# A change to a kernel

A Trainium2 kernel in raw Bass. Each change is traced through the code before it is run; then its result is given, and at the end why.

## The inputs

The reference program's inputs, by name, type and shape:

~~~text
x: float32 [32, 64, 512]
ctx_4096: float32 [32, 64, 512]
pos_BxS2: int32 [32, 64]
mask_BxSxS2_ik0: int32 [32, 64, 64]
L0_xattn_Wq: float32 [512, 4096]
L0_xattn_Wk: float32 [512, 1024]
L0_xattn_Wv: float32 [512, 1024]
L0_xattn_Wo: float32 [4096, 512]
L0_ffn_kernel: float32 [512, 512]
L0_ffn_bias: float32 [512]
~~~

## The kernel

This version passes the check below. Parts that the changes do not touch are left out, as marked.

~~~python
from contextlib import ExitStack
import numpy as np
import concourse.bass as bass
from concourse import mybir
F32 = mybir.dt.float32
F32R = mybir.dt.float32r
BF16 = mybir.dt.bfloat16
FP16 = mybir.dt.float16
I32 = mybir.dt.int32
U32 = mybir.dt.uint32
U8 = mybir.dt.uint8
ALU = mybir.AluOpType
ACT = mybir.ActivationFunctionType
AX = mybir.AxisListType
HALVES = 2
GROUPS = 8
CHUNKS = 2
STEPS = HALVES * GROUPS * CHUNKS
PAIRS = 4 * STEPS
HALF = 8 * GROUPS
RING = 2
WO_RING = 6
PROJ = 3
SCALE = float(1.0 / np.sqrt(np.float32(128.0)))
FIRST = -4
END = PAIRS + 13
ROWS = slice(0, 64), slice(64, 128)
X_AT = {-2: 4, -1: 5, 0: 6, 1: 7} | {HALF - 4 + t: 8 + t for t in range(8)}
ROPE_AT = {t: 4 + t for t in range(4)} | {HALF - 4 + t: 8 + t for t in range(8)}
FFN_AT = {HALF + 4 + t: t for t in range(8)} | {PAIRS + 2 + t: 8 + t for t in range(8)}
def is_last(n):
    return n > PAIRS + 1 and n in FFN_AT
def v_tile(n):
    s, t = (n - 3) // 4, (n - 3) % 4
    return (s, t) if 0 <= s < STEPS and (s // 2) % 2 == 0 else None
def v_count(s, t):
    return 4 * (2 * (s // 4) + s % 2) + t + 1
def x_place(T):
    return 16 * (T // 8) + T % 8 // 4, T % 4
def quant_parts(n):
    return [divmod(3 * (n - 10) + r, 17) for r in range(3) if n >= 10 and 3 * (n - 10) + r < 17 * 8]
# ... lines 42 to 58 left out
STREAM = weight_stream()
PLACE = {w[1:]: i for i, w in enumerate(STREAM)}
def streamed(n, early):
    return [i for i, w in enumerate(STREAM) if w[0] == n and (w[1] == "o" and w[3] >= 2) == early]
def lo_on_dve(i):
    _, kind, a, _ = STREAM[i]
    return kind == "c" and a < 2 or kind == "v" and a < 2
def lo_count(i):
    return sum(lo_on_dve(j) == lo_on_dve(i) for j in range(i + 1))
def kind_count(i):
    return sum(STREAM[j][1] == STREAM[i][1] for j in range(i + 1))
# ... lines 70 to 90 left out
BANKS = bank_uses()
BANK = {use: i % PROJ for i, use in enumerate(BANKS)}
BEFORE = {use: BANKS[i - PROJ] if i >= PROJ else None for i, use in enumerate(BANKS)}
def tiles(s):
    return [8 * (s // 16) + 4 * (s % 2) + t for t in range(4)]
def build(nc, x, ctxT, pos, mask, wq, wk, wv, wo, fkT, fbias, table, eye, out):
    ctx = ExitStack()
    with ctx:
        def sb(name, shape, dt):
            return ctx.enter_context(nc.sbuf_tensor(name, shape, dt))
        def pb(name, shape):
            return ctx.enter_context(nc.psum_tensor(name, shape, F32))
        def sem(name):
            return ctx.enter_context(nc.semaphore(name))
        XH, XL = sb("XH", [128, 4, 1024], F32R), sb("XL", [128, 4, 1024], F32R)
        CH, CL = sb("CH", [128, 4, 1024], F32R), sb("CL", [128, 4, 1024], F32R)
        acc = sb("acc", [128, 8, 512], F32)
        COS, SIN = sb("COS", [128, 1024], F32), sb("SIN", [128, 1024], F32)
        qT = sb("qT", [128, 2, 8, 4, 64], F32)
        kT = sb("kT", [128, 2, 512], F32)
        VS, PS = sb("VS", [128, 2, 8, 256], F32R), sb("PS", [128, 2, 256], F32R)
        QH, QL = sb("QH", [128, 4, 4, 128], F32R), sb("QL", [128, 4, 4, 128], F32R)
        KH, KL = sb("KH", [128, 4, 128], F32R), sb("KL", [128, 4, 128], F32R)
        UH, UL = sb("UH", [128, 4, 256], F32R), sb("UL", [128, 4, 256], F32R)
        OH, OL = sb("OH", [128, WO_RING, 512], F32R), sb("OL", [128, WO_RING, 512], F32R)
        raw = sb("raw", [128, RING, 512], F32)
        rawx, rawm = sb("rawx", [128, 512], F32), sb("rawm", [128, 512], F32)
        AH, AL = sb("AH", [128, 2, 4, 128], F32R), sb("AL", [128, 2, 4, 128], F32R)
        t2 = sb("t2", [128, 512], F32)
        PL = sb("PL", [128, 2, 256], F32R)
        sm = sb("sm", [128, 2, 256], F32)
# ... lines 122 to 124 left out
        F = sb("F", [128, 1024], FP16)
        FH, FL = (F[:, 512 * i:512 * i + 512].rearrange("p (k t) -> p k t", k=4) for i in range(2))
# ... lines 127 to 131 left out
        amax, pw = tiny[:, 44:60], tiny[:, 60:76]
        proj = pb("proj", [128, PROJ, 512])
        pS = pb("pS", [128, 512])
        pT = pb("pT", [128, 512])
        pV = pb("pV", [128, 2, 512])
        pO = pb("pO", [128, 512])
        d_pos, d_eye, d_fk = sem("d_pos"), sem("d_eye"), sem("d_fk")
        d_x = [sem(f"d_x{j}") for j in range(8)]
        d_out = [sem(f"d_out{j}") for j in range(8)]
        d_raw = [sem(f"d_raw{j}") for j in range(RING)]
        d_rawx, d_rawm = sem("d_rawx"), sem("d_rawm")
        d_cs = [sem(f"d_cs{j}") for j in range(8)]
        e_xt, e_ct, e_qp, e_kp, e_vp = sem("e_xt"), sem("e_ct"), sem("e_qp"), sem("e_kp"), sem("e_vp")
        e_qk, e_pt, e_pv, e_op = sem("e_qk"), sem("e_pt"), sem("e_pv"), sem("e_op")
        e_ft, e_fm, e_wt = sem("e_ft"), sem("e_fm"), sem("e_wt")
        a_hi, a_xh, a_cs, a_sc, a_ex = sem("a_hi"), sem("a_xh"), sem("a_cs"), sem("a_sc"), sem("a_ex")
        a_ph, a_px, a_ah, a_vh, a_fh, a_w4 = (sem("a_ph"), sem("a_px"), sem("a_ah"), sem("a_vh"), sem("a_fh"),
                                              sem("a_w4"))
        v_const, v_idx, v_stat, v_xn, v_fn = sem("v_const"), sem("v_idx"), sem("v_stat"), sem("v_xn"), sem("v_fn")
        v_lo, v_xl, v_qc, v_qs, v_kc, v_ks = sem("v_lo"), sem("v_xl"), sem("v_qc"), sem("v_qs"), sem("v_kc"), sem("v_ks")
        v_sm, v_mx, v_ri, v_pn, v_pl, v_al = sem("v_sm"), sem("v_mx"), sem("v_ri"), sem("v_pn"), sem("v_pl"), sem("v_al")
        v_vl, v_ac, v_mk, v_fl, v_fa, v_q = sem("v_vl"), sem("v_ac"), sem("v_mk"), sem("v_fl"), sem("v_fa"), sem("v_q")
        g_lo, g_qr, g_kr, g_rs, g_fb = sem("g_lo"), sem("g_qr"), sem("g_kr"), sem("g_rs"), sem("g_fb")
        def freed(use):
            kind, i = use
            return {"x": (v_xl, i + 1), "q": (v_qs, i + 1), "k": (v_ks, i + 1), "v": (v_vl, i + 1),
                    "f": (v_fl, i + 1), "m": (v_fa, i + 1), "w": (a_w4, i + 1)}[kind]
        def lo_made(i):
            return (v_lo if lo_on_dve(i) else g_lo), lo_count(i)
        def weight(kind, a, b):
            k4 = lambda r: r.rearrange("p (k d) -> p k d", k=4)
            g = a % GROUPS
            if kind == "q":
                return QH[:, b], QL[:, b], wq[4 * g + b], k4
            if kind == "k":
                return KH[:, :, :], KL[:, :, :], wk[g], k4
            if kind == "v":
                c = slice(128 * (a % 2), 128 * (a % 2) + 128)
                return UH[:, :, c], UL[:, :, c], wv[g], k4
            if kind == "o":
                r = (4 * a + b) % WO_RING
                return OH[:, r], OL[:, r], wo[4 * g + b], lambda v: v
            c = slice(512 * (a % 2) + 128 * b, 512 * (a % 2) + 128 * b + 128)
            return CH[:, :, c], CL[:, :, c], ctxT[8 * (a // 16) + 4 * (a % 2) + b], k4
        def x_norm(T):
            if T < 4:
                return qT[:, 0].rearrange("p a h t -> p (a h t)")[:, 512 * T:512 * T + 512]
            if T < 6:
                return qT[:, 1].rearrange("p a h t -> p (a h t)")[:, 512 * T - 1024:512 * T - 512]
            return rawx[:, :]
        def x_source(T):
            return acc[:, T, :] if T < 8 else rawx[:, :]
        def cs_rows(T):
            if T < 2:
                return sm[:, T]
            if T < 4:
                return t2[:, 256 * T - 512:256 * T - 256]
            if T < 8:
                return qT[:, 1].rearrange("p a h t -> p (a h t)")[:, 256 * T - 1024:256 * T - 768]
            return F[:, 512 * (T % 2):512 * (T % 2) + 512].bitcast(F32)
        def cs_turned(T):
            where = (pS, pT, pO, pV[:, 0])[T] if T < 4 else pS
            return where[:, 256:512].rearrange("p (k t) -> p k t", k=2)
        def ln_place(T):
            if T is not None and T < 4:
                return amax[:, 2 * T:2 * T + 2], amax[:, 8 + T:9 + T], amax[:, 12 + T:13 + T]
            return mv0, ve0, rs0
# ... lines 199 to 204 left out
        LN = {use: i for i, use in enumerate(ln_order)}
# ... lines 206 to 212 left out
        RAWM = {use: i for i, use in enumerate(rawm_order)}
        RAWM_LOADED, filled = {}, 0
        for use in rawm_order:
            filled += 32 if use[0] == "mask" else 16
            RAWM_LOADED[use] = filled
        def rawm_freed(use):
            i = RAWM[use]
            if not i:
                return None
            kind, j = rawm_order[i - 1]
            return {"mask": (v_mk, j + 1), "fk": (v_q, 20 * j + 20), "bias": (g_fb, j + 1)}[kind]
        def mask_at(n):
            return n - 1 if 0 <= n - 1 < 8 else n - (HALF - 2) + 8 if 0 <= n - (HALF - 2) < 8 else None
        block = ctx.enter_context(nc.Block())
        @block.sync
        def _(sp):
            def load_stream(n, early):
                for i in streamed(n, early):
                    _, kind, a, b = STREAM[i]
                    _, _, src, view = weight(kind, a, b)
                    if i >= RING:
                        s, v = lo_made(i - RING)
                        sp.wait_ge(s, v)
                    sp.dma_start(view(raw[:, i % RING, :]), src).then_inc(d_raw[i % RING], 16)
            def load_bias(f):
                s, v = rawm_freed(("bias", f))
                sp.wait_ge(s, v)
                sp.dma_start(rawm[:, :], fbias).then_inc(d_rawm, 16)
            def store(f):
                sp.wait_ge(v_fa, f + 1)
                sp.dma_start(out[f], acc[:, f % 8, :]).then_inc(d_out[f % 8], 16)
            sp.dma_start(idx.bitcast(I32), pos).then_inc(d_pos, 16)
# ... lines 245 to 249 left out
            for n in range(FIRST, END):
                if is_last(n):
                    load_bias(FFN_AT[n])
                if n in X_AT and X_AT[n] >= 8:
                    T = X_AT[n]
# ... lines 255 to 263 left out
                if m is not None:
                    before = rawm_freed(("mask", m))
                    if before:
                        sp.wait_ge(*before)
                    for i in range(2):
                        sp.dma_start(rawm[64 * i:64 * i + 64, 0:128].rearrange("q (b k) -> q b k", b=2).bitcast(I32),
# ... lines 270 to 291 left out
        @block.tensor
        def _(pe):
            def three(dst, left, right):
                last = len(left) - 1
                for k, ((lh, ll), (rh, rl)) in enumerate(zip(left, right)):
                    pe.matmul(dst, lh, rh, start=k == 0, stop=False)
                    pe.matmul(dst, lh, rl, start=False, stop=False)
                    made = pe.matmul(dst, ll, rh, start=False, stop=k == last)
                return made
            def bank(use):
                before = BEFORE[use]
                if before:
                    s, v = freed(before)
                    pe.wait_ge(s, v)
                return BANK[use]
            def turn(b, src, n):
                for k in range(n):
                    made = pe.transpose(proj[:, b, 128 * k:128 * k + 128], src[:, 128 * k:128 * k + 128], ident[:, :])
                return made
            def turn_x(T):
                b = bank(("x", T))
                pe.wait_ge(v_xn, T + 1)
                turn(b, x_norm(T), 4).then_inc(e_xt, 1)
            def turn_f(f):
                b = bank(("f", f))
                pe.wait_ge(v_fn, f + 1)
                turn(b, rawx, 4).then_inc(e_ft, 1)
            def turn_rope(T):
                v = cs_turned(T)
                pe.wait_ge(d_cs[T % 8], 16 * (T // 8) + 16)
                if T in ROPE_AT.values():
                    n = next(n for n in ROPE_AT if ROPE_AT[n] == T)
                    if n - 5 >= 0:
                        pe.wait_ge(a_sc, n - 4)
                    pe.wait_ge(a_cs, 2 * T)
                for k in range(2):
                    made = pe.transpose(v[:, k], cs_rows(T)[:, 128 * k:128 * k + 128], ident[:, :])
                made.then_inc(e_ct, 1)
            def ffn(f):
                b = bank(("m", f))
                pe.wait_ge(v_fl, f + 1)
                if f == 0:
                    pe.wait_ge(a_w4, 8)
                for k in range(4):
                    pe.matmul(proj[:, b, :], FH[:, k], W4[:, k], start=k == 0, stop=False)
                    made = pe.matmul(proj[:, b, :], FL[:, k], W4[:, k], start=False, stop=k == 3)
                made.then_inc(e_fm, 1)
            def project_q(n):
                s, h = n // 4, n % 4
                b = bank(("q", n))
                c = slice(512 * (s % 2), 512 * (s % 2) + 512)
                pe.wait_ge(*lo_made(PLACE["q", s // 2, h]))
                if h == 0 and s % 16 < 2:
                    pe.wait_ge(v_xl, tiles(s)[3] + 1)
                three(proj[:, b, :], [(QH[:, h, k], QL[:, h, k]) for k in range(4)],
                      [(XH[:, k, c], XL[:, k, c]) for k in range(4)]).then_inc(e_qp, 1)
            def project_k(s):
                b = bank(("k", s))
                c = slice(512 * (s % 2), 512 * (s % 2) + 512)
                pe.wait_ge(*lo_made(PLACE["k", s // 2, 0]))
                if s % 16 < 2:
                    for t in range(4):
                        pe.wait_ge(*lo_made(PLACE["c", s, t]))
                three(proj[:, b, :], [(KH[:, k], KL[:, k]) for k in range(4)],
                      [(CH[:, k, c], CL[:, k, c]) for k in range(4)]).then_inc(e_kp, 1)
            def project_v(s, t):
                j = 4 * (s % 2) + t
                c = slice(128 * j, 128 * j + 128)
                b = bank(("v", v_count(s, t) - 1))
                for G in (s // 2, s // 2 + 1):
                    pe.wait_ge(*lo_made(PLACE["v", G, 0]))
                pe.wait_ge(*lo_made(PLACE["c", s - s % 16 + s % 2, t]))
                three(proj[:, b, 0:256], [(CH[:, k, c], CL[:, k, c]) for k in range(4)],
                      [(UH[:, k, :], UL[:, k, :]) for k in range(4)]).then_inc(e_vp, 1)
            def scores(m):
                s, p = m // 4, m % 4
                pe.wait_ge(g_qr, 4 * s + 4)
                pe.wait_ge(g_kr, s + 1)
                if m:
                    pe.wait_ge(a_sc, m)
                if m + 4 in ROPE_AT:
                    pe.wait_ge(a_cs, 2 * ROPE_AT[m + 4] + 2)
                for hp in range(2):
                    for b in range(2):
                        made = pe.matmul(pS[:, 128 * hp + 64 * b:128 * hp + 64 * b + 64],
                                         qT[:, s % 2, 2 * p + b, 2 * hp:2 * hp + 2, :].rearrange("p h t -> p (h t)"),
                                         kT[:, s % 2, 128 * p + 64 * b:128 * p + 64 * b + 64], start=True, stop=True)
                made.then_inc(e_qk, 1)
            def turn_p(m):
                pe.wait_ge(v_pn, m + 1)
                if m:
                    pe.wait_ge(v_pl, 2 * m)
                for hp in range(2):
                    made = pe.transpose(pT[:, 128 * hp:128 * hp + 128], sm[:, m % 2, 128 * hp:128 * hp + 128],
                                        ident[:, :])
                made.then_inc(e_pt, 1)
            def values(m):
                s, p = m // 4, m % 4
                G = s // 2
# ... lines 391 to 395 left out
                pe.wait_ge(a_px, 2 * m + 2)
                pe.wait_ge(v_vl, v_count(s - 2 * (G % 2), p))
                if m:
                    pe.wait_ge(v_al, m)
                for b in range(2):
                    pe.matmul(pV[:, b, 0:256], VS[:, b, j, c], PS[:, b, :], start=True, stop=False)
                    made = pe.matmul(pV[:, b, 0:256], VS[:, b, j, c], PL[:, b, :], start=False, stop=True)
                made.then_inc(e_pv, 1)
            def project_o(m):
                G = m // 8
# ... lines 406 to 417 left out
                for h in range(4):
                    pe.wait_ge(*lo_made(PLACE["o", G, h]))
                    made = pe.matmul(pO[:, :], AH[:, m % 2, h], OL[:, rs[h]], start=False, stop=h == 3)
                made.then_inc(e_op, 1)
            pe.wait_ge(d_eye, 16)
            for T in range(4):
# ... lines 424 to 462 left out
        def _(act):
            def high(n, early):
                for i in streamed(n, early):
                    _, kind, a, b = STREAM[i]
                    hi, _, _, view = weight(kind, a, b)
                    act.wait_ge(d_raw[i % RING], 16 * (i // RING) + 16)
                    if kind == "q" and a:
                        act.wait_ge(e_qp, 4 * (2 * a - 1) + b + 1)
                    if kind == "k" and a:
                        act.wait_ge(e_kp, 2 * a)
                    if kind == "v" and a - a % 2:
                        act.wait_ge(e_vp, v_count(2 * (a - a % 2) - 3, 3))
                    if kind == "o" and 4 * a + b >= WO_RING:
                        act.wait_ge(e_op, 8 * ((4 * a + b - WO_RING) // 4) + 8)
                    if kind == "c" and a >= 16:
                        act.wait_ge(e_kp, a - 1)
                        act.wait_ge(e_vp, v_count(a - 4, 3))
                    act.copy(hi, view(raw[:, i % RING, :])).then_inc(a_hi, 1)
            def x_high(T):
                s, _ = x_place(T)
                c = slice(128 * (T % 8), 128 * (T % 8) + 128)
                act.wait_ge(e_xt, T + 1)
                if s >= 16:
                    act.wait_ge(e_qp, 4 * (s - 2) + 4)
                act.copy(XH[:, :, c], proj[:, BANK["x", T], :].rearrange("p (k t) -> p k t", k=4)).then_inc(a_xh, 1)
            def f_high(f):
                act.wait_ge(e_ft, f + 1)
                if f:
                    act.wait_ge(e_fm, f)
                else:
                    act.wait_ge(e_ct, 16)
                act.copy(FH[:, :, :], proj[:, BANK["f", f], :].rearrange("p (k t) -> p k t", k=4)).then_inc(a_fh, 1)
            def rope(T):
                s, _ = x_place(T)
                c = slice(128 * (T % 8), 128 * (T % 8) + 128)
                act.wait_ge(e_ct, T + 1)
                if s >= 16:
                    act.wait_ge(v_qs, 4 * (s - 2) + 4)
                    act.wait_ge(v_ks, s - 1)
                act.copy(COS[:, c], cs_turned(T)[:, 0, :]).then_inc(a_cs, 1)
                act.copy(SIN[:, c], cs_turned(T)[:, 1, :]).then_inc(a_cs, 1)
            for T in range(4):
                x_high(T)
                if T == 0:
                    high(FIRST - 1, False)
            for T in range(4):
                rope(T)
            for n in range(FIRST, END):
                m = n - 5
                high(n, True)
                if 0 <= m < PAIRS:
                    act.wait_ge(e_qk, m + 1)
                    if m >= 2:
                        act.wait_ge(e_pt, m - 1)
                    act.mul(sm[:, m % 2, :], pS[:, 0:256], SCALE).then_inc(a_sc, 1)
                if 0 <= m - 1 < PAIRS:
                    act.wait_ge(e_pt, m)
                    if m - 1:
                        act.wait_ge(e_pv, m - 1)
                    for i in range(2):
                        act.copy(PS[ROWS[i], i, :], pT[ROWS[i], 0:256]).then_inc(a_ph, 1)
                    for i in range(2):
                        act.wait_ge(a_ph, 2 * (m - 1) + i + 1)
                        act.copy(PS[ROWS[1 - i], i, :], PS[ROWS[i], i, :].bitcast(F32)).then_inc(a_px, 1)
                if 0 <= m - 2 < PAIRS:
                    act.wait_ge(e_pv, m - 1)
                    if m - 2 >= 2:
                        act.wait_ge(e_op, m - 3)
                    act.copy(AH[:, m % 2].rearrange("p h (b t) -> p b h t", b=2),
                             pV[:, :, 0:256].rearrange("p b (h t) -> p b h t", h=4)).then_inc(a_ah, 1)
                if 0 <= m < PAIRS:
                    v4 = sm[:, m % 2, :].rearrange("p (a k) -> p a k", a=4)
                    act.wait_ge(v_mx, m + 1)
                    if m:
                        act.wait_ge(v_ri, m)
                    for a in range(4):
                        made = act.activation(v4[:, a], v4[:, a], ACT.Exp, bias=nmx[:, a:a + 1],
                                              accum_out=rsum[:, a:a + 1])
                    made.then_inc(a_ex, 1)
                if is_last(n):
                    f_high(FFN_AT[n])
                high(n, False)
                if n in ROPE_AT:
                    rope(ROPE_AT[n])
                if v_tile(n):
                    s, t = v_tile(n)
                    v = v_count(s, t)
                    b = BANK["v", v - 1]
                    act.wait_ge(e_vp, v)
                    if s >= 2:
                        act.wait_ge(e_pv, 4 * (s - 2) + t + 1)
                    for i in range(2):
                        act.copy(VS[ROWS[i], i, 4 * (s % 2) + t, :], proj[ROWS[i], b, 0:256]).then_inc(a_vh, 1)
                for i, c in quant_parts(n):
                    if c == 16:
                        d = slice(128 * (i // 2), 128 * (i // 2) + 128)
                        act.wait_ge(e_wt, i + 1)
                        act.copy(W4[:, 2 * (i % 2):2 * (i % 2) + 2, d],
                                 proj[:, BANK["w", i], 0:256].rearrange("p (k t) -> p k t", k=2)).then_inc(a_w4, 1)
                if n in X_AT:
                    x_high(X_AT[n])
# ... lines 564 to 566 left out
        def _(dve):
            def statistics(kind, i):
                at = LN[kind, i]
                mv, ve, _ = ln_place(i if kind == "x" else None)
                src, factor = (x_source(i), 1.0) if kind == "x" else (acc[:, i % 8, :], 1024.0)
                if kind == "x":
                    if i < 8:
                        dve.wait_ge(d_x[i], 16)
                    else:
                        dve.wait_ge(d_rawx, 16 * (i - 7))
                else:
                    dve.wait_ge(v_ac, HALF * (i // 8) + 56 + i % 8 + 1)
                dve.bn_stats(st6, src).then_inc(v_stat, 1)
                dve.wait_ge(v_stat, 3 * at + 1)
                dve.bn_aggr(mv, st6).then_inc(v_stat, 1)
                dve.wait_ge(v_stat, 3 * at + 2)
                dve.tensor_scalar(ve, mv[:, 1:2], 1e-5, 1.0 / factor ** 2, ALU.add, ALU.mult).then_inc(v_stat, 1)
            def normalise(kind, i):
                at = LN[kind, i]
                mv, _, rs = ln_place(i if kind == "x" else None)
                dve.wait_ge(g_rs, at + 1)
                if kind == "x":
                    if i == 7:
                        dve.wait_ge(e_xt, 7)
                    dve.tensor_scalar(x_norm(i), x_source(i), mv[:, 0:1], rs, ALU.subtract, ALU.mult).then_inc(v_xn, 1)
                    return
                if i % 8 == 0:
                    dve.wait_ge(e_xt, 16)
                if i:
                    dve.wait_ge(e_ft, i)
                dve.tensor_scalar(rawx[:, :], acc[:, i % 8, :], mv[:, 0:1], rs, ALU.subtract, ALU.mult).then_inc(v_fn, 1)
            def x_low(T):
                c = slice(128 * (T % 8), 128 * (T % 8) + 128)
                dve.wait_ge(a_xh, T + 1)
                dve.tensor_tensor(XL[:, :, c], proj[:, BANK["x", T], :].rearrange("p (k t) -> p k t", k=4),
                                  XH[:, :, c].bitcast(F32), ALU.subtract).then_inc(v_xl, 1)
            def f_low(f):
                dve.wait_ge(a_fh, f + 1)
                dve.tensor_tensor(FL[:, :, :], proj[:, BANK["f", f], :].rearrange("p (k t) -> p k t", k=4),
                                  FH[:, :, :], ALU.subtract).then_inc(v_fl, 1)
            def ffn_add(f):
                dve.wait_ge(e_fm, f + 1)
                dve.wait_ge(g_fb, f + 1)
                dve.tensor_tensor(acc[:, f % 8, :], proj[:, BANK["m", f], :], acc[:, f % 8, :],
                                  ALU.add).then_inc(v_fa, 1)
            def rotate(b, dst, j0, c_made, s_made, t2_freed):
                c = slice(512 * j0, 512 * j0 + 512)
                src = proj[:, b, :]
                dve.tensor_tensor(dst, src.rearrange("p (a t) -> p a t", t=64),
                                  COS[:, c].rearrange("p (a t) -> p a t", t=64), ALU.mult).then_inc(c_made, 1)
                if t2_freed:
                    dve.wait_ge(*t2_freed)
                dve.tensor_tensor(t2[0:64, :], src[64:128], SIN[64:128, c], ALU.mult)
                dve.tensor_tensor(t2[64:128, :], src[0:64], SIN[0:64, c], ALU.mult).then_inc(s_made, 1)
            A, B = (F[:, 512 * i:512 * i + 512].bitcast(F32) for i in range(2))
            A3, B3 = (a.rearrange("p (b k) -> p b k", k=32) for a in (A, B))
            AI = A.bitcast(I32)
            g, p = amax[:, 0:8], pw[:, 0:8]
            gi, pi = g.bitcast(I32), p.bitcast(I32)
            def each(a):
                return a.unsqueeze(2).broadcast_to([128, 8, 32])
            def quantise(i, step):
                if step:
                    dve.wait_ge(v_q, 20 * i + step)
                if step == 0:
                    dve.wait_ge(d_fk, 16 * i + 16)
# ... lines 633 to 637 left out
                if step == 3:
                    return dve.scalar_tensor_tensor(g, p, 1.5, g, ALU.mult, ALU.is_lt)
                if step == 4:
                    return dve.tensor_scalar(g, g, 0.25, 0.25, ALU.mult, ALU.add)
                if step == 5:
                    return dve.tensor_tensor(p, p, g, ALU.mult)
                if step == 6:
                    return dve.tensor_scalar(gi, pi, -1.0, float(0x7F000000), ALU.mult, ALU.add)
                if step == 7:
                    return dve.tensor_tensor(A3, A3, each(g), ALU.mult)
                if step == 8:
                    return dve.tensor_scalar(AI, AI, 0x7FFFFFFF, None, ALU.bitwise_and)
                if step == 9:
                    if i:
                        dve.wait_ge(e_wt, i)
                    return dve.tensor_scalar(B, A, 5.0, 2.0, ALU.is_gt, ALU.mult)
                if step in (10, 11):
                    return dve.scalar_tensor_tensor(B, A, (3.5, 2.5)[step - 10], B, ALU.is_gt, ALU.add)
                if step == 12:
                    return dve.tensor_scalar(B, B, 2.0, None, ALU.mult)
                if step in (13, 14, 15, 16):
                    return dve.scalar_tensor_tensor(B, A, (1.75, 1.25, 0.75, 0.25)[step - 13], B, ALU.is_gt, ALU.add)
                if step == 17:
                    return dve.tensor_scalar(p, p, 0.5 / 1024.0, None, ALU.mult)
                if step == 18:
                    return dve.tensor_tensor(A3, B3, each(p), ALU.mult)
                dve.wait_ge(d_rawm, RAWM_LOADED["fk", i])
                return dve.scalar_tensor_tensor(B.bitcast(U32), rawm[:, 0:256].bitcast(U32), 0x80000000,
                                                A.bitcast(U32), ALU.bitwise_and, ALU.bitwise_or)
            PART = [range(0, 1), range(1, 5), range(5, 9)] + [range(k, k + 1) for k in range(9, 20)]
# ... lines 668 to 673 left out
            dve.wait_ge(v_idx, 1)
            dve.tensor_scalar(pw, amax, 0.0, 512.0, ALU.is_lt, ALU.mult).then_inc(v_idx, 1)
            dve.wait_ge(v_idx, 2)
            dve.tensor_tensor(amax, amax, pw, ALU.add).then_inc(v_idx, 1)
# ... lines 678 to 687 left out
            for n in range(FIRST, END):
# ... lines 689 to 703 left out
                if 0 <= n < PAIRS:
                    s, h = n // 4, n % 4
                    dve.wait_ge(e_qp, n + 1)
                    if s >= 2:
                        dve.wait_ge(e_qk, 4 * (s - 2) + 4)
                    if h == 0 and s % 16 < 2:
                        dve.wait_ge(a_cs, 2 * tiles(s)[3] + 2)
                    if s == 0:
                        dve.wait_ge(e_xt, 4)
                    if s == 1:
                        dve.wait_ge(e_xt, 6)
                        dve.wait_ge(e_ct, 8)
                    k_first = n >= 2 and (n - 1) % 4 == 1
                    t2_freed = (g_kr, (n - 1) // 4 + 1) if k_first else (g_qr, n) if n else (e_ct, 4)
                    rotate(BANK["q", n], qT[:, s % 2, :, h, :], s % 2, v_qc, v_qs, t2_freed)
                if 0 <= m < PAIRS:
                    v = sm[:, m % 2, :]
                    j = m % 8
                    dve.wait_ge(a_sc, m + 1)
                    if m % HALF < 8:
                        dve.wait_ge(v_mk, 8 * (m // HALF) + j + 1)
                    if not m:
                        dve.wait_ge(v_const, 4)
                    dve.copy_predicated(v.rearrange("p (h k) -> p h k", h=2),
                                        mk[:, j:j + 1, :].broadcast_to([128, 2, 128]),
                                        neg.unsqueeze(2).broadcast_to([128, 2, 128])).then_inc(v_sm, 1)
                    dve.wait_ge(v_sm, m + 1)
# ... lines 731 to 747 left out
                if 0 <= m < PAIRS:
# ... lines 749 to 751 left out
                    dve.wait_ge(v_ri, m + 1)
                    dve.tensor_tensor(v4, v4, rinv.unsqueeze(2).broadcast_to([128, 4, 64]), ALU.mult).then_inc(v_pn, 1)
                if n - 1 > PAIRS and n - 1 in FFN_AT:
                    ffn_add(FFN_AT[n - 1])
                if is_last(n):
                    f_low(FFN_AT[n])
                for i in streamed(n, False):
                    if lo_on_dve(i):
# ... lines 760 to 762 left out
                        dve.tensor_tensor(lo, view(raw[:, i % RING, :]), hi.bitcast(F32),
                                          ALU.subtract).then_inc(v_lo, 1)
                k = mask_at(n)
                if k is not None:
                    dve.wait_ge(d_rawm, RAWM_LOADED["mask", k])
                    dve.tensor_scalar(mk[:, k % 8, :], rawm[:, 0:128].bitcast(I32), 0.0, None,
                                      ALU.is_equal).then_inc(v_mk, 1)
                if 0 <= n < PAIRS and n % 4 == 1:
                    s = n // 4
                    dve.wait_ge(e_kp, s + 1)
                    if s >= 2:
                        dve.wait_ge(e_qk, 4 * (s - 2) + 4)
                    rotate(BANK["k", s], kT[:, s % 2, :].rearrange("p (a t) -> p a t", t=64), s % 2, v_kc, v_ks,
                           (g_qr, n + 1))
                if v_tile(n):
                    s, t = v_tile(n)
                    v = v_count(s, t)
                    b = BANK["v", v - 1]
                    dve.wait_ge(a_vh, 2 * v)
                    for i in range(2):
                        made = dve.tensor_tensor(VS[ROWS[1 - i], i, 4 * (s % 2) + t, :], proj[ROWS[i], b, 0:256],
                                                 VS[ROWS[i], i, 4 * (s % 2) + t, :].bitcast(F32), ALU.subtract)
                    made.then_inc(v_vl, 1)
                for i, c in quant_parts(n):
                    for step in PART[c] if c < 14 else ():
                        quantise(i, step).then_inc(v_q, 1)
                if n - 1 in FFN_AT and n - 1 < PAIRS:
# ... lines 790 to 795 left out
        def _(pool):
            def inverse(kind, i):
                at = LN[kind, i]
                _, ve, rs = ln_place(i if kind == "x" else None)
                pool.wait_ge(v_stat, 3 * at + 3)
                if not at:
                    pool.wait_ge(v_const, 1)
                pool.tensor_tensor(rs, ve, mhalf, ALU.pow).then_inc(g_rs, 1)
            def low(n, early):
                for i in streamed(n, early):
                    if not lo_on_dve(i):
                        _, kind, a, b = STREAM[i]
                        hi, lo, _, view = weight(kind, a, b)
                        pool.wait_ge(a_hi, i + 1)
                        pool.tensor_tensor(lo, view(raw[:, i % RING, :]), hi.bitcast(F32),
                                           ALU.subtract).then_inc(g_lo, 1)
            def gather(T):
                if T == 0:
                    pool.wait_ge(v_idx, 5)
                if T == 8:
                    pool.wait_ge(e_wt, 8)
                if T >= 10:
                    pool.wait_ge(e_ct, T - 1)
                pool.indirect_dma_start(
                    out=cs_rows(T), out_offset=None, in_=table,
                    in_offset=bass.IndirectOffsetOnAxis(ap=idx[:, T:T + 1].bitcast(U32), axis=0)
                ).then_inc(d_cs[T % 8], 16)
            def add_bias(f):
                pool.wait_ge(v_fn, f + 1)
                pool.wait_ge(d_rawm, RAWM_LOADED["bias", f])
                pool.tensor_tensor(acc[:, f % 8, :], acc[:, f % 8, :], rawm[:, :], ALU.add).then_inc(g_fb, 1)
            def add_turned(dst, c_made, s_made, count, made):
                pool.wait_ge(c_made, count)
                pool.wait_ge(s_made, count)
                pool.tensor_tensor(dst, dst, t2[:, :].rearrange("p (a t) -> p a t", t=64), ALU.add).then_inc(made, 1)
            for T in range(4):
                gather(T)
                inverse("x", T)
            low(FIRST - 1, False)
            for n in range(FIRST, END):
                if is_last(n):
                    inverse("f", FFN_AT[n])
                    add_bias(FFN_AT[n])
                if n in X_AT:
                    inverse("x", X_AT[n])
                if n in FFN_AT and not is_last(n):
                    inverse("f", FFN_AT[n])
                low(n, True)
                if 0 <= n < PAIRS:
                    add_turned(qT[:, n // 4 % 2, :, n % 4, :], v_qc, v_qs, n + 1, g_qr)
                if n in FFN_AT and not is_last(n):
                    add_bias(FFN_AT[n])
                low(n, False)
                if n < 0:
                    gather(n + 8)
                if n == HALF - 5:
                    gather(8)
                    gather(9)
                if n in ROPE_AT and 8 <= ROPE_AT[n] < 14:
                    gather(ROPE_AT[n] + 2)
                if 0 <= n < PAIRS and n % 4 == 1:
                    s = n // 4
                    add_turned(kT[:, s % 2, :].rearrange("p (a t) -> p a t", t=64), v_kc, v_ks, s + 1, g_kr)
def rope_table():
    inv = (np.float32(1.0) / np.float32(10000.0) ** (np.arange(0, 128, 2, dtype=np.float32) / np.float32(128)))
    f = np.arange(512, dtype=np.float32)[:, None] * inv.astype(np.float32)[None, :]
    c, s = np.cos(f), np.sin(f)
    return np.ascontiguousarray(np.concatenate([c, c, s, -s], axis=1).astype(np.float32))
def kernel(x, ctx_4096, pos_BxS2, mask_BxSxS2_ik0, L0_xattn_Wq, L0_xattn_Wk, L0_xattn_Wv, L0_xattn_Wo,
           L0_ffn_kernel, L0_ffn_bias):
    import concourse.bacc as _bacc
    from concourse.bass_utils import run_bass_kernel_spmd as _run
    nc = _bacc.Bacc("TRN2", target_bir_lowering=False, num_devices=1)
    c = np.ascontiguousarray
    wide = lambda w: c(np.asarray(w).reshape(4, 128, -1, 128).transpose(2, 1, 0, 3))
    arrays = {
        "x": c(np.asarray(x).reshape(16, 128, 512)),
        "ctxT": c(np.asarray(ctx_4096).reshape(16, 128, 4, 128).transpose(0, 3, 2, 1)),
        "pos": c(np.asarray(pos_BxS2).reshape(16, 128).T),
        "mask": c(np.asarray(mask_BxSxS2_ik0)),
        "wq": wide(L0_xattn_Wq),
        "wk": wide(L0_xattn_Wk),
        "wv": wide(L0_xattn_Wv),
        "wo": c(np.asarray(L0_xattn_Wo).reshape(32, 128, 512)),
        "fkT": c(np.asarray(L0_ffn_kernel).T.reshape(4, 128, 512)),
        "fbias": c(np.broadcast_to(np.asarray(L0_ffn_bias)[None, :], (128, 512))),
        "table": rope_table(),
        "eye": np.eye(128, dtype=np.float32),
    }
    aps = [nc.dram_tensor(n, a.shape, mybir.dt.from_np(a.dtype), kind="ExternalInput").ap() for n, a in arrays.items()]
    out = nc.dram_tensor("out", (16, 128, 512), F32, kind="ExternalOutput").ap()
    build(nc, *aps, out)
    r = _run(nc, [arrays], core_ids=[0])
    return np.asarray(r.results[0]["out"]).reshape(32, 64, 512)
~~~

## The check

Each version is built for the chip and then run in the instruction-level simulator with its race detector on. The run must end, and the outputs must be finite and agree with the reference within bounds. A version can fail by a data race, a semaphore race, a deadlock, NaN or inf, wrong values, a read of memory that it has not written, or a refusal by the build. The simulator fills memory that was never written with NaN and refuses most reads of bytes that still belong to an earlier tile. The race detector takes semaphore waits and drains, with what follows from them, as order. Queue order serves between TensorE's matmuls and transposes, except in the row-tile case below; on another engine it does not order a compute instruction's write after an earlier compute instruction's read, whatever the distance. It also counts as data races, when nothing orders them, two engines on one PSUM bank and 32-partition quadrant, reads included; two matmuls from different row tiles of one tiling mode into one bank and quadrant; and two Pool instructions in which different Q7 cores both read or both write the same 16 partitions, the cores being counted from each operand's start partition. A wait on an engine's compute instruction covers its earlier compute instructions. Most reads of SBUF or PSUM bytes last written under another tensor's name are refused, padding included.

## Change 1, to the kernel above

~~~diff
--- before.py
+++ after.py
@@ -147,15 +147,16 @@
         a_hi, a_xh, a_cs, a_sc, a_ex = sem("a_hi"), sem("a_xh"), sem("a_cs"), sem("a_sc"), sem("a_ex")
         a_ph, a_px, a_ah, a_vh, a_fh, a_w4 = (sem("a_ph"), sem("a_px"), sem("a_ah"), sem("a_vh"), sem("a_fh"),
                                               sem("a_w4"))
+        a_qx, a_kx = sem("a_qx"), sem("a_kx")
         v_const, v_idx, v_stat, v_xn, v_fn = sem("v_const"), sem("v_idx"), sem("v_stat"), sem("v_xn"), sem("v_fn")
-        v_lo, v_xl, v_qc, v_qs, v_kc, v_ks = sem("v_lo"), sem("v_xl"), sem("v_qc"), sem("v_qs"), sem("v_kc"), sem("v_ks")
+        v_lo, v_xl, v_qc, v_kc = sem("v_lo"), sem("v_xl"), sem("v_qc"), sem("v_kc")
         v_sm, v_mx, v_ri, v_pn, v_pl, v_al = sem("v_sm"), sem("v_mx"), sem("v_ri"), sem("v_pn"), sem("v_pl"), sem("v_al")
         v_vl, v_ac, v_mk, v_fl, v_fa, v_q = sem("v_vl"), sem("v_ac"), sem("v_mk"), sem("v_fl"), sem("v_fa"), sem("v_q")
-        g_lo, g_qr, g_kr, g_rs, g_fb = sem("g_lo"), sem("g_qr"), sem("g_kr"), sem("g_rs"), sem("g_fb")
+        g_lo, g_rs, g_fb = sem("g_lo"), sem("g_rs"), sem("g_fb")
+        g_qs, g_ks, g_qr, g_kr = sem("g_qs"), sem("g_ks"), sem("g_qr"), sem("g_kr")
         def freed(use):
             kind, i = use
-            return {"x": (v_xl, i + 1), "q": (v_qs, i + 1), "k": (v_ks, i + 1), "v": (v_vl, i + 1),
-                    "f": (v_fl, i + 1), "m": (v_fa, i + 1), "w": (a_w4, i + 1)}[kind]
+            return {"x": v_xl, "q": a_qx, "k": a_kx, "v": v_vl, "f": v_fl, "m": v_fa, "w": a_w4}[kind], i + 1
         def lo_made(i):
             return (v_lo if lo_on_dve(i) else g_lo), lo_count(i)
         def weight(kind, a, b):
@@ -497,10 +498,13 @@
                 c = slice(128 * (T % 8), 128 * (T % 8) + 128)
                 act.wait_ge(e_ct, T + 1)
                 if s >= 16:
-                    act.wait_ge(v_qs, 4 * (s - 2) + 4)
-                    act.wait_ge(v_ks, s - 1)
+                    act.wait_ge(g_qs, 4 * (s - 2) + 4)
+                    act.wait_ge(g_ks, s - 1)
                 act.copy(COS[:, c], cs_turned(T)[:, 0, :]).then_inc(a_cs, 1)
                 act.copy(SIN[:, c], cs_turned(T)[:, 1, :]).then_inc(a_cs, 1)
+            def exchange(b, made):
+                act.copy(t2[0:64, :], proj[64:128, b, :])
+                act.copy(t2[64:128, :], proj[0:64, b, :]).then_inc(made, 1)
             for T in range(4):
                 x_high(T)
                 if T == 0:
@@ -515,6 +519,15 @@
                     if m >= 2:
                         act.wait_ge(e_pt, m - 1)
                     act.mul(sm[:, m % 2, :], pS[:, 0:256], SCALE).then_inc(a_sc, 1)
+                if 0 <= n < PAIRS:
+                    act.wait_ge(v_qc, n + 1)
+                    if n:
+                        act.wait_ge(g_qr, n)
+                    else:
+                        act.wait_ge(e_ct, 4)
+                    if n >= 2 and (n - 1) % 4 == 1:
+                        act.wait_ge(g_kr, (n - 1) // 4 + 1)
+                    exchange(BANK["q", n], a_qx)
                 if 0 <= m - 1 < PAIRS:
                     act.wait_ge(e_pt, m)
                     if m - 1:
@@ -544,6 +557,11 @@
                 high(n, False)
                 if n in ROPE_AT:
                     rope(ROPE_AT[n])
+                if 0 <= n < PAIRS and n % 4 == 1:
+                    s = n // 4
+                    act.wait_ge(v_kc, s + 1)
+                    act.wait_ge(g_qr, n + 1)
+                    exchange(BANK["k", s], a_kx)
                 if v_tile(n):
                     s, t = v_tile(n)
                     v = v_count(s, t)
@@ -609,15 +627,10 @@
                 dve.wait_ge(g_fb, f + 1)
                 dve.tensor_tensor(acc[:, f % 8, :], proj[:, BANK["m", f], :], acc[:, f % 8, :],
                                   ALU.add).then_inc(v_fa, 1)
-            def rotate(b, dst, j0, c_made, s_made, t2_freed):
+            def times_cos(b, dst, j0):
                 c = slice(512 * j0, 512 * j0 + 512)
-                src = proj[:, b, :]
-                dve.tensor_tensor(dst, src.rearrange("p (a t) -> p a t", t=64),
-                                  COS[:, c].rearrange("p (a t) -> p a t", t=64), ALU.mult).then_inc(c_made, 1)
-                if t2_freed:
-                    dve.wait_ge(*t2_freed)
-                dve.tensor_tensor(t2[0:64, :], src[64:128], SIN[64:128, c], ALU.mult)
-                dve.tensor_tensor(t2[64:128, :], src[0:64], SIN[0:64, c], ALU.mult).then_inc(s_made, 1)
+                return dve.tensor_tensor(dst, proj[:, b, :].rearrange("p (a t) -> p a t", t=64),
+                                         COS[:, c].rearrange("p (a t) -> p a t", t=64), ALU.mult)
             A, B = (F[:, 512 * i:512 * i + 512].bitcast(F32) for i in range(2))
             A3, B3 = (a.rearrange("p (b k) -> p b k", k=32) for a in (A, B))
             AI = A.bitcast(I32)
@@ -713,9 +726,7 @@
                     if s == 1:
                         dve.wait_ge(e_xt, 6)
                         dve.wait_ge(e_ct, 8)
-                    k_first = n >= 2 and (n - 1) % 4 == 1
-                    t2_freed = (g_kr, (n - 1) // 4 + 1) if k_first else (g_qr, n) if n else (e_ct, 4)
-                    rotate(BANK["q", n], qT[:, s % 2, :, h, :], s % 2, v_qc, v_qs, t2_freed)
+                    times_cos(BANK["q", n], qT[:, s % 2, :, h, :], s % 2).then_inc(v_qc, 1)
                 if 0 <= m < PAIRS:
                     v = sm[:, m % 2, :]
                     j = m % 8
@@ -772,8 +783,8 @@
                     dve.wait_ge(e_kp, s + 1)
                     if s >= 2:
                         dve.wait_ge(e_qk, 4 * (s - 2) + 4)
-                    rotate(BANK["k", s], kT[:, s % 2, :].rearrange("p (a t) -> p a t", t=64), s % 2, v_kc, v_ks,
-                           (g_qr, n + 1))
+                    times_cos(BANK["k", s], kT[:, s % 2, :].rearrange("p (a t) -> p a t", t=64),
+                              s % 2).then_inc(v_kc, 1)
                 if v_tile(n):
                     s, t = v_tile(n)
                     v = v_count(s, t)
@@ -824,9 +835,12 @@
                 pool.wait_ge(v_fn, f + 1)
                 pool.wait_ge(d_rawm, RAWM_LOADED["bias", f])
                 pool.tensor_tensor(acc[:, f % 8, :], acc[:, f % 8, :], rawm[:, :], ALU.add).then_inc(g_fb, 1)
-            def add_turned(dst, c_made, s_made, count, made):
+            def times_sin(j0, exchanged, count, made):
+                pool.wait_ge(exchanged, count)
+                pool.tensor_tensor(t2[:, :], t2[:, :], SIN[:, 512 * j0:512 * j0 + 512], ALU.mult).then_inc(made, 1)
+            def add_turned(dst, s_made, c_made, count, made):
+                pool.wait_ge(s_made, count)
                 pool.wait_ge(c_made, count)
-                pool.wait_ge(s_made, count)
                 pool.tensor_tensor(dst, dst, t2[:, :].rearrange("p (a t) -> p a t", t=64), ALU.add).then_inc(made, 1)
             for T in range(4):
                 gather(T)
@@ -842,7 +856,11 @@
                     inverse("f", FFN_AT[n])
                 low(n, True)
                 if 0 <= n < PAIRS:
-                    add_turned(qT[:, n // 4 % 2, :, n % 4, :], v_qc, v_qs, n + 1, g_qr)
+                    s, h = n // 4, n % 4
+                    if h == 0 and s % 16 < 2:
+                        pool.wait_ge(a_cs, 2 * tiles(s)[3] + 2)
+                    times_sin(s % 2, a_qx, n + 1, g_qs)
+                    add_turned(qT[:, s % 2, :, h, :], g_qs, v_qc, n + 1, g_qr)
                 if n in FFN_AT and not is_last(n):
                     add_bias(FFN_AT[n])
                 low(n, False)
@@ -855,12 +873,13 @@
                     gather(ROPE_AT[n] + 2)
                 if 0 <= n < PAIRS and n % 4 == 1:
                     s = n // 4
-                    add_turned(kT[:, s % 2, :].rearrange("p (a t) -> p a t", t=64), v_kc, v_ks, s + 1, g_kr)
+                    times_sin(s % 2, a_kx, s + 1, g_ks)
+                    add_turned(kT[:, s % 2, :].rearrange("p (a t) -> p a t", t=64), g_ks, v_kc, s + 1, g_kr)
 def rope_table():
     inv = (np.float32(1.0) / np.float32(10000.0) ** (np.arange(0, 128, 2, dtype=np.float32) / np.float32(128)))
     f = np.arange(512, dtype=np.float32)[:, None] * inv.astype(np.float32)[None, :]
     c, s = np.cos(f), np.sin(f)
-    return np.ascontiguousarray(np.concatenate([c, c, s, -s], axis=1).astype(np.float32))
+    return np.ascontiguousarray(np.concatenate([c, c, -s, s], axis=1).astype(np.float32))
 def kernel(x, ctx_4096, pos_BxS2, mask_BxSxS2_ik0, L0_xattn_Wq, L0_xattn_Wk, L0_xattn_Wv, L0_xattn_Wo,
            L0_ffn_kernel, L0_ffn_bias):
     import concourse.bacc as _bacc
~~~

### Trace

1. Hunks in order.
- Semaphores: adds `a_qx`, `a_kx`, `g_qs`, `g_ks`; drops `v_qs`, `v_ks`. `freed` for "q" and "k" banks now names `a_qx`, `a_kx`.
- ACT `rope`: the waits before overwriting COS/SIN move to `g_qs`, `g_ks`. New `exchange` copies `proj` halves into the opposite halves of `t2`.
- ACT loop: q exchange after `act.mul`, waits `v_qc`, `g_qr`/`e_ct`, `g_kr`.
- ACT loop: k exchange at `n % 4 == 1`, waits `v_kc`, `g_qr`.
- DVE: `rotate` becomes `times_cos`, writing `qT`/`kT` only; the `t2_freed` waits leave DVE (three hunks).
- Pool: `times_sin` multiplies `t2` in place by SIN; `add_turned` waits swapped.
- Pool loop: `a_cs` wait, then `times_sin` and `add_turned` for q; the same two calls for k.
- `rope_table`: `s, -s` becomes `-s, s`.

2. Values. Old: `t2[0:64] = src[64:128] * SIN[64:128]`, and SIN rows 64..127 held `-s`; `t2[64:128] = src[0:64] * s`. New: `t2[0:64]` holds `proj[64:128]` and is multiplied by SIN rows 0..63, now `-s`; rows 64..127 get `proj[0:64] * s`. The same products in fp32, over the same columns `512 * j0`. The sign swap compensates exactly.

3. Legality. `exchange` reads PSUM on ACT and writes fp32 SBUF, 64 partitions, start 64 to start 0. The passing code has both forms separately: a PSUM read in `act.copy(PS[ROWS[i], i, :], pT[ROWS[i], 0:256])` and a partition shift in `act.copy(PS[ROWS[1 - i], ...], PS[ROWS[i], ...])`. The Trainium skill, page "PSUM — Partial Sum Buffer", gives ScalarE PSUM reads of any dtype at element alignment. Pool's `times_sin` touches only SBUF, all operands from partition 0, so each Q7 core keeps its 16 partitions. No new buffer; two more semaphores net.

4. The `proj` bank. Do DVE and ACT read one bank together? For q n=0: DVE `times_cos` increments `v_qc` to 1, ACT waits `v_qc >= 1` before `exchange`. n=127: `v_qc >= 128`, met by 128 increments. k at n=1, 5, 125: `v_kc >= 1, 2, 32`. PE reuse waits on `a_qx >= i+1`, raised by the second copy, which covers the first copy and follows the DVE read. Bank order comes from `bank_uses`, left out.

5. `t2` writers on ACT against Pool's last read. Sequence of uses: q0, q1, k0, q2, q3, q4, q5, k1, q6.
- q0: `e_ct >= 4` covers `turn_rope(2)`, `turn_rope(3)`, which read `cs_rows` in `t2`.
- q1: `g_qr >= 1`, the add of q0.
- k0 (n=1): `g_qr >= 2`, the add of q1.
- q2: `(2-1) % 4 == 1`, so `g_kr >= 1`, plus `g_qr >= 2`.
- q6: `g_kr >= 2`; q126: `g_kr >= 32`; k31 at n=125: `g_qr >= 126`.
Each add follows its `times_sin` through `g_qs`/`g_ks`, so both Pool reads precede the overwrite. Within Pool: `times_sin` waits `a_qx >= n+1`, `add_turned` waits `g_qs >= n+1`, and the next `times_sin` follows the previous add through ACT's wait. All under the name `t2`.

6. `qT`, `kT`. DVE's write still waits `e_qk >= 4*(s-2)+4`, which follows `scores` waiting on `g_qr >= 4s+4` and `g_kr >= s+1`, hence Pool's earlier adds. Pool's add waits `v_qc`/`v_kc`. The removed `t2_freed` waits on DVE also ordered DVE behind Pool's adds; DVE no longer touches `t2` here, and neighbouring `qT` heads are disjoint slices `h`.

7. SIN read moved to Pool. Written by ACT `rope`. s=0: `tiles(0)[3] = 3`, `a_cs >= 8`; s=1: `a_cs >= 16`; s=16: T=11, `a_cs >= 24`; s=17: T=15, `a_cs >= 32`. The k read at n=4s+1 comes after that wait in Pool's stream. Also ACT's `a_qx` increment covers its earlier `rope` copies.

8. COS/SIN overwrite. T=8: `x_place(8) = (16, 0)`, waits `g_qs >= 60`, `g_ks >= 15`: q59 and k14, the last users of columns 0:512. T=12: s=17, `g_qs >= 64`, `g_ks >= 16`, the last users of 512:1024. Is COS covered? `g_qs` count 60 follows `a_qx` 60, which follows `v_qc >= 60`; likewise `g_ks` 15 through `a_kx` and `v_kc`. The DVE reads of COS are ordered transitively.

9. Deadlock around `rope`. ACT `rope(8)` is at n=60 and needs Pool's iterations 59 and 57, already issued. `rope(12)` at n=64 needs q63 and k15 (n=61). DVE at n=4 waits `a_cs >= 16`, from `rope(7)` at ACT n=3, which stands after exchange q3 and needs no DVE n=4 work. At n=64 `a_cs >= 24` comes from `rope(11)` at ACT n=63. Pool `gather(T)` for T≥10 follows the q add of the same n, and `turn_rope` waits `a_cs >= 2T`: gather(10) at n=60 waits `e_ct >= 9`, which depends on gather(8) at n=59. No cycle.

10. Deadlock inside an iteration. ACT's exchange n now blocks on `v_qc >= n+1`, ahead of the `a_ph`/`a_px`, `a_ah`, `a_ex` and `high(n, False)` work of iteration n. `times_cos` stands near the head of DVE's iteration, and needs `e_qp >= n+1`. Does `project_q(n)` need ACT work later than the exchange? Its weights come through `lo_made`, whose iteration is set by `weight_stream`, left out, as are PE's loop (lines 424 to 462) and DVE lines 689 to 703. In the printed order, DVE's own `v_lo`, `v_vl`, `v_pn` work of iteration n follows the q rotation, and Pool's `low(n, False)` followed an add that waited on `v_qc >= n+1` in the passing code; so `project_q(n)` cannot need those. `act.mul` of m=n-5 precedes the exchange. Remaining exposure is a DVE wait in 689 to 703 on `a_ph` or `a_ah` of the same n.

11. The k exchange at ACT n waits `v_kc` from DVE late in n, after `a_ex`, `a_hi` of n, both issued earlier on ACT. DVE's later `a_vh` wait is met after the k exchange, which needs only `v_kc` and `g_qr >= n+1`; Pool's add needs `low(n, True)` (`a_hi` from `high(n, True)`, earlier) and `inverse`, which waits on DVE `v_stat`, placed in left-out lines and already ahead of `g_qr` before. PE's `bank` wait on `a_kx` replaces `v_ks` at the same iteration; ACT reaches it after `e_pt >= m`, `e_pv >= m-1`, `e_op >= m-3`, which DVE's path through `a_ex` already required.

12. Semaphore soundness. Each new semaphore has one incrementing engine, in order, by 1, so every count names one instruction.

13. Forecast. No fault follows from the printed lines. The riskiest new access is ACT's write of `t2` over Pool's reads, closed by `act.wait_ge(g_qr, n)` and `act.wait_ge(g_kr, (n - 1) // 4 + 1)`. The residual risk is a cycle through the early `v_qc` wait and left-out lines. The version is expected to pass.

Verdict before the run: it passes the check (chance of passing: 72 in 100).

### Result

The version passed the check. It also gave the right result on a Trainium2 chip.

## Why change 1 passed

A near version failed with a data race:

~~~text
PsumBankConflict: PSUM bank conflict (core 0): DVE READ(proj) and the earlier Activation READ(proj) both use PSUM bank 0, partitions 64-95, and nothing orders them: the earlier instruction is Activation instruction #21 and engine DVE is only synchronized with Activation instructions through #20.
Prior Instruction I-8888 : ACT TensorCopy wait:S[e_ct]>=4 out=[dt.float32@t2_set:[[512, 64], [1, 512]]] in=[dt.float32@proj_set+98304:[[1536, 64], [1, 512]]] 
[cut]
~~~

From that version to this one:

~~~diff
--- before.py
+++ after.py
@@ -157,6 +157,5 @@
         def freed(use):
             kind, i = use
-            return [(s, i + 1) for s in {"x": (v_xl,), "q": (a_qx, v_qc), "k": (a_kx, v_kc), "v": (v_vl,),
-                                         "f": (v_fl,), "m": (v_fa,), "w": (a_w4,)}[kind]]
+            return {"x": v_xl, "q": a_qx, "k": a_kx, "v": v_vl, "f": v_fl, "m": v_fa, "w": a_w4}[kind], i + 1
         def lo_made(i):
             return (v_lo if lo_on_dve(i) else g_lo), lo_count(i)
@@ -304,6 +303,6 @@
                 before = BEFORE[use]
                 if before:
-                    for s, v in freed(before):
-                        pe.wait_ge(s, v)
+                    s, v = freed(before)
+                    pe.wait_ge(s, v)
                 return BANK[use]
             def turn(b, src, n):
@@ -500,6 +499,4 @@
                 act.wait_ge(e_ct, T + 1)
                 if s >= 16:
-                    act.wait_ge(v_qc, 4 * (s - 2) + 4)
-                    act.wait_ge(v_kc, s - 1)
                     act.wait_ge(g_qs, 4 * (s - 2) + 4)
                     act.wait_ge(g_ks, s - 1)
@@ -524,5 +521,5 @@
                     act.mul(sm[:, m % 2, :], pS[:, 0:256], SCALE).then_inc(a_sc, 1)
                 if 0 <= n < PAIRS:
-                    act.wait_ge(e_qp, n + 1)
+                    act.wait_ge(v_qc, n + 1)
                     if n:
                         act.wait_ge(g_qr, n)
@@ -563,5 +560,5 @@
                 if 0 <= n < PAIRS and n % 4 == 1:
                     s = n // 4
-                    act.wait_ge(e_kp, s + 1)
+                    act.wait_ge(v_kc, s + 1)
                     act.wait_ge(g_qr, n + 1)
                     exchange(BANK["k", s], a_kx)
~~~

The easiest place to break was the `proj` bank. Before the change, the COS and SIN products both read it on DVE, so only one engine read a q or k bank. The change gives it a second reader, ACT's `exchange`.

The rule comes from the Trainium skill, page "PSUM — Partial Sum Buffer": two engines on one bank and 32-partition quadrant collide, read against read included. The check counts this as a race, and the message agrees.

`act.wait_ge(v_qc, n + 1)` and `act.wait_ge(v_kc, s + 1)` start `exchange` only after `times_cos` has finished. The near version waited there on `e_qp` and `e_kp`, as DVE does, so one matmul released both readers.

The message fits. `wait:S[e_ct]>=4` is the `n == 0` branch. `proj_set+98304` is 64 × 1536, partition 64 of bank 0, so I-8888 is `act.copy(t2[0:64, :], proj[64:128, b, :])` for q0. The DVE read is cut off; it is likely `times_cos` for q0. The k exchange had the same gap, which is read from the code and not run to a report.

The same waits let `a_qx` and `a_kx` alone free the bank, and let `g_qs` and `g_ks` cover DVE's reads of COS. The table's `-s, s` keeps the products unchanged. The chip run gave the right result.

The trace in hindsight. Step 10 lists the remaining exposure too narrowly: a wait on `a_px` or `a_ah` ahead of `project_q(n)` in PE's left-out loop would close the same cycle as a DVE wait. Step 4 decided it, by asking whether DVE and ACT read one bank together and closing with `v_qc` and `v_kc`; steps 2, 5 and 8 closed values, `t2` and COS/SIN. Step 13 ranked the `t2` overwrite as riskiest, while the near version broke at the bank of step 4. Steps 10 and 11 rested on left-out lines: PE's loop, `weight_stream` and DVE's `a_ex` wait. The pass settles that no cycle runs through the early `v_qc` wait. The build and the chip run settle step 3's untried form, a PSUM read on ACT with a partition shift.

To carry over. When a change moves one of a PSUM bank's readers to another engine, check that one of the two readers is ordered behind the other, and that they do not both wait only on the matmul's semaphore, since two reads of one bank and quadrant collide when nothing orders them. Then check that the semaphore freeing the bank follows both reads.
